# A change to a kernel

A Trainium2 kernel in raw Bass. Each change is traced through the code before it is run; then its result is given, and at the end why.

## The inputs

The reference program's inputs, by name, type and shape:

~~~text
L0_attn_x: float32 [16, 256, 128]
L0_attn_Wq: float32 [128, 128]
L0_attn_bq: float32 [128]
L0_attn_Wk: float32 [128, 128]
L0_attn_bk: float32 [128]
L0_attn_Wv: float32 [128, 128]
L0_attn_bv: float32 [128]
L0_attn_Wo: float32 [128, 128]
L0_attn_bo: float32 [128]
L0_ffn_gate_w: float32 [32, 128]
L0_ffn_gate_bias: float32 [32]
L0_ffn_expert_gate: float32 [32, 64, 128]
L0_ffn_expert_up: float32 [32, 64, 128]
L0_ffn_expert_down: float32 [32, 128, 64]
L0_ffn_shared_gate: float32 [128, 128]
L0_ffn_shared_up: float32 [128, 128]
L0_ffn_shared_down: float32 [128, 128]
~~~

## The kernel

This version passes the check below. Parts that the changes do not touch are left out, as marked.

~~~python
import concourse.bass as bass
from concourse import mybir
from contextlib import ExitStack
TOKENS, DIM = 4096, 128
SEQ, HEADS, HEAD_DIM = 256, 16, 8
EXPERTS, INTER = 32, 64
EXPERT_GROUPS, TOP_K, TOP_GROUPS = 4, 8, 2
ROUTED_SCALING = 2.5
LN_EPS = 1e-5
GROUP = 512
GROUPS = TOKENS // GROUP
TILES = GROUP // 128
SEQS = GROUP // SEQ
CHUNK = 64
CHUNKS = SEQ // CHUNK
QUADS = HEADS // 4
BLOCKS = EXPERTS * INTER // 128 + 1
ROUTED = BLOCKS - 1
PIECES = 4
PIECE = ROUTED // PIECES
SLOTS = BLOCKS
LAG = 4
RING = 4
EARLY_BLOCKS = 9
EARLY_COLS, LATE_COLS = slice(0, 128 * EARLY_BLOCKS), slice(128 * EARLY_BLOCKS, 128 * BLOCKS)
WARM = {"x1": 6, "x1T": 2, "up": 1, "weight": 4, "den": 3, "between": 2}
HALVES = (slice(0, GROUP // 2), slice(GROUP // 2, GROUP))
OUT_SLOTS = (7, 8)
FIRST_BLOCKS = (slice(0, 1), slice(1, 2), slice(2, 4))
POOL_LOWS = (9, 10, 11)
VECTOR_LOWS = BLOCKS - len(POOL_LOWS)
CONST_COLS = {"ident": 128, "block": 128, "tri": 64, "ones": 32, "lower": 16, "head": 4, "spread": 256}
def attention_moe_kernel(nc, xT_d, x_d, attn_w_d, attn_cols_d, bo_d, gate_bias_d,
                         up_d, down_d, const_d, out_d):
    F32, F32R = mybir.dt.float32, mybir.dt.float32r
    ALU = mybir.AluOpType
    ACT = mybir.ActivationFunctionType
    AX = mybir.AxisListType
    ctx = ExitStack()
    with ctx:
        def sb(name, shape, dt=F32):
            return ctx.enter_context(nc.sbuf_tensor(name, shape, dt))
        def sem(name):
            return ctx.enter_context(nc.semaphore(name))
# ... lines 45 to 90 left out
        NE = TILES * EXPERTS
        NG = TILES * EXPERT_GROUPS
# ... lines 93 to 101 left out
        weight_wide = sb("weight_wide", [128, 2 * PIECE, GROUP])
        units = [sb(f"units{i}", [128, GROUP]) for i in range(RING)]
# ... lines 104 to 114 left out
        weight_d = nc.dram_tensor("weight_d", (2, EXPERTS, GROUP), F32).ap()
        banks = [ctx.enter_context(nc.psum_tensor(f"bank{i}", [128, 512], F32)) for i in range(8)]
# ... lines 117 to 122 left out
        def score_bank(m, i):
            return (mid_banks + up_banks + [y_bank] + mid_banks)[i] if m == 0 else ([o_bank, work_bank] + mid_banks)[i % QUADS]
        def spread_banks(m):
            return (work_bank, y_bank) if m == 0 else mid_banks
# ... lines 127 to 134 left out
        gate_loaded, up_loaded, down_loaded, gate_split, up_split, down_split, setup_chain = (
            sem(n) for n in ("gate_loaded", "up_loaded", "down_loaded", "gate_split", "up_split", "down_split", "setup_chain"))
        bias_mm, bias_done, xT_loaded, q_proj = (sem(n) for n in ("bias_mm", "bias_done", "xT_loaded", "q_proj"))
        wqk_split, xT_hi_done, xT_lo_done = (sem(n) for n in ("wqk_split", "xT_hi_done", "xT_lo_done"))
        q_exp, k_proj, k_exp, q_masked, first_masked = (
            sem(n) for n in ("q_exp", "k_proj", "k_exp", "q_masked", "first_masked"))
        v_proj, v_copied, v_spread, kT_turned = (sem(n) for n in ("v_proj", "v_copied", "v_spread", "kT_turned"))
        kT_copied, kv_ready, kv_odd_ready, kv_copied, k_scanned = (
            sem(n) for n in ("kT_copied", "kv_ready", "kv_odd_ready", "kv_copied", "k_scanned"))
        qk_sum_done, scores_ready, probs_done, o_ready = (sem(n) for n in ("qk_sum_done", "scores_ready", "probs_done", "o_ready"))
        den_ready, den_copied, inv_done, inv_turned = (sem(n) for n in ("den_ready", "den_copied", "inv_done", "inv_turned"))
        inv_copied, attn_done, proj_ready, x_tok_loaded = (sem(n) for n in ("inv_copied", "attn_done", "proj_ready", "x_tok_loaded"))
        x_bias_done, resid_done, ln_chain, var1_done = (sem(n) for n in ("x_bias_done", "resid_done", "ln_chain", "var1_done"))
        rstd1_done, x1_done, x1_turned, x1T_copied = (sem(n) for n in ("rstd1_done", "x1_done", "x1_turned", "x1T_copied"))
        x1_hi_done, x1_lo_done, gate_ready, gate_exp, exp_turned = (
            sem(n) for n in ("x1_hi_done", "x1_lo_done", "gate_ready", "gate_exp", "exp_turned"))
        route_chain, weight_done, weight_turned, weightT_copied = (sem(n) for n in ("route_chain", "weight_done", "weight_turned", "weightT_copied"))
        weight_written, g_ready, u_ready, silu_done = (sem(n) for n in ("weight_written", "g_ready", "u_ready", "silu_done"))
        gated_done, hidden_done, down_done, y_copied = (sem(n) for n in ("gated_done", "hidden_done", "down_done", "y_copied"))
        hidden_hi_done, hidden_lo_done, pool_lo_done = (sem(n) for n in ("hidden_hi_done", "hidden_lo_done", "pool_lo_done"))
        y_turned, resid2_done, ln2_chain, var2_done = (sem(n) for n in ("y_turned", "resid2_done", "ln2_chain", "var2_done"))
        rstd2_done, neg_mean2_done, shift2_done = (sem(n) for n in ("rstd2_done", "neg_mean2_done", "shift2_done"))
        out_done, out_stored, last_done = (sem(n) for n in ("out_done", "out_stored", "last_done"))
        wide_loaded = [sem(f"wide_loaded{p}") for p in range(PIECES)]
        first_loaded = [sem(f"first_loaded{i}") for i in range(len(FIRST_BLOCKS))]
        def loads_of(p, groups):
            return 32 * (groups - 1 if p == 0 and groups > 0 else groups)
        def reached(count):
            return max(count, 0)
        def vector_lows(n):
            return n + 1 - sum(i <= n for i in POOL_LOWS)
        def ready_blocks(n, g):
            if g == 0 and n in (1, 2, 3):
                return ((), (0,), (1, 2))[n - 1]
            return (n - 1,) if n >= 1 else ()
        def block_at(n, g):
            return n if g < GROUPS - 1 else (n + 1) % BLOCKS
        def place(n, g):
            return (BLOCKS * g + n) % RING
        def schedule(slot):
            def steps(g, *slots, ffn=False, mid=False, front=False, tail=False):
                for n in slots:
                    slot(n, g, g % 2, ffn=ffn, mid=mid, front=front, tail=tail)
            steps(-2, *range(5, SLOTS), front=True)
            steps(-1, *range(7), mid=True)
            steps(-1, 5, 10, front=True)
            steps(-1, *range(7, 14), mid=True)
            steps(-1, 11, 12, 13, front=True)
            steps(0, 0, ffn=True)
            steps(-1, 14, front=True)
            steps(0, 1, ffn=True)
            steps(-1, 14, 16, mid=True)
            steps(0, 2, ffn=True)
            steps(-1, 15, 16, front=True)
            steps(0, 0, 1, 2, mid=True)
            steps(0, *range(3, SLOTS), ffn=True, mid=True, front=True)
            for g in range(1, GROUPS + 1):
                steps(g, *range(SLOTS), ffn=g < GROUPS, mid=g < GROUPS - 1, front=g < GROUPS - 2, tail=True)
        block = ctx.enter_context(nc.Block())
        @block.sync
        def _(sp):
            sp.dma_start(attn_w[:, :], attn_w_d).then_inc(w_attn_loaded, 16)
            sp.dma_start(attn_cols[:, :], attn_cols_d).then_inc(w_attn_loaded, 16)
            def slot(n, g, u, ffn, mid, front, tail):
                m, f = g + 1, g + 2
                if front and f > 0 and n == 5:
                    at = f * GROUP
                    sp.wait_ge(v_proj, reached(SEQS * f))
                    sp.sem_inc(apart, 1)
                    sp.dma_start(xT[:, :], xT_d[:, at:at + GROUP]).then_inc(xT_loaded, 16)
                if front and f > 0 and n == 12:
                    load_rows(f)
                    if f == 1:
                        sp.wait_ge(up_loaded, 16)
                        sp.sem_inc(apart, 1)
                        sp.dma_start(down_raw, down_d).then_inc(down_loaded, 16)
                if g == -2 and n == 5:
                    sp.dma_start(const[:, :], const_d).then_inc(const_loaded, 16)
                    sp.dma_start(row_bias[:, :], bo_d.partition_broadcast(128)).then_inc(const_loaded, 16)
                    sp.dma_start(gate_bias[:, :], gate_bias_d.partition_broadcast(128)).then_inc(const_loaded, 16)
                    load_rows(0)
                    sp.dma_start(gate_raw, up_d[:, 0:BLOCKS * 128]).then_inc(gate_loaded, 16)
                    sp.dma_start(up_raw, up_d[:, BLOCKS * 128:2 * BLOCKS * 128]).then_inc(up_loaded, 16)
                if g == GROUPS and n == 8:
                    for h, (done, count) in enumerate(((last_done, 1), (out_done, 2 * GROUPS - 1))):
                        tiles, at = slice(2 - 2 * h, 4 - 2 * h), (GROUPS - 1) * GROUP + 256 * (1 - h)
                        sp.wait_ge(done, count)
                        sp.sem_inc(apart, 1)
                        sp.dma_start(out_d[at:at + 256, :].rearrange("(a p) c -> p a c", p=128),
                                     out_sb[:, tiles, :]).then_inc(out_stored, 16)
                if tail and n == 8 and g < GROUPS:
                    t = g - 1
                    at = t * GROUP
                    sp.wait_ge(out_done, reached(2 * (t + 1)))
                    sp.sem_inc(apart, 1)
                    sp.dma_start(out_d[at:at + GROUP, :].rearrange("(a p) c -> p a c", p=128),
                                 out_sb[:, :, :]).then_inc(out_stored, 16)
                late = (5, 9) if g < GROUPS - 1 else (4, 7)
                if ffn and n in late:
                    load_wide(2 + late.index(n), g, u)
                if mid and n == 14:
                    for p in range(PIECES):
                        sp.wait_ge(wide_loaded[p], loads_of(p, m))
                        sp.sem_inc(apart, 1)
                    sp.wait_ge(weightT_copied, reached(m + 1))
                    sp.sem_inc(apart, 1)
                    sp.dma_start(weight_d[1 - u], weightT[:, :]).then_inc(weight_written, 16)
                if mid and n == 16:
                    if m == 0:
                        load_first()
                    else:
                        load_wide(0, m, 1 - u)
                if ffn and n == 2:
                    load_wide(1, g, u)
            def load_rows(m):
                sp.wait_ge(x_bias_done, reached(m))
                sp.sem_inc(apart, 1)
                sp.dma_start(x_tok[:, :, :], x_d[m * GROUP:(m + 1) * GROUP, :].rearrange("(a p) c -> p a c", p=128)
                             ).then_inc(x_tok_loaded, 16)
            def load_first():
                sp.wait_ge(weight_written, 16)
                sp.sem_inc(apart, 1)
                sp.wait_ge(gate_split, 3)
                sp.sem_inc(apart, 1)
                src = weight_d[0].rearrange("(b e) t -> e b t", e=2)
                for i, blocks in enumerate(FIRST_BLOCKS):
                    for e in range(2):
                        sp.dma_start(weight_wide[64 * e:64 * e + 64, blocks, :],
                                     src[e, blocks, :].partition_broadcast(64)).then_inc(first_loaded[i], 16)
            def load_wide(p, g, u):
                sp.wait_ge(weight_written, reached(16 * (g + 1)))
                sp.sem_inc(apart, 1)
                if g == 0:
                    sp.wait_ge(gate_split, 3)
                    sp.sem_inc(apart, 1)
                sp.wait_ge(hidden_done, reached(ROUTED * g + (1 if p == 1 else PIECE * (p - 1))))
                sp.sem_inc(apart, 1)
                src = weight_d[u].rearrange("(b e) t -> e b t", e=2)
                for e in range(2):
                    sp.dma_start(weight_wide[64 * e:64 * e + 64, PIECE * (p % 2):PIECE * (p % 2 + 1), :],
                                 src[e, PIECE * p:PIECE * (p + 1), :].partition_broadcast(64)
                                 ).then_inc(wide_loaded[p], 16)
            schedule(slot)
            sp.wait_ge(out_stored, 16 * (GROUPS + 1))
        @block.tensor
        def _(pe):
            def mm(out, lhsT, rhs, start=True, stop=True, **k):
                return nc.tensor.matmul(out, lhsT, rhs, start=start, stop=stop, **k)
            pe.wait_ge(setup_chain, 2)
            for _ in range(4):
                mm(y_bank[:, 0:256], unread[:, 0:128], unread[:, 128:384])
            pe.wait_ge(w_attn_loaded, 32)
            def up(n, g, u):
                if n == 0:
                    pe.wait_ge(x1_hi_done, reached(g + 1))
                    pe.wait_ge(x1_lo_done, reached(g + 1))
                if g == 0 and n in (0, EARLY_BLOCKS):
                    pe.wait_ge(gate_split, 2 if n == 0 else 3)
                    pe.wait_ge(up_split, 2 if n == 0 else 3)
                cols = slice(128 * block_at(n, g), 128 * block_at(n, g) + 128)
                for k, hi, lo, ready in ((2 * n, gate_hi, gate_lo, g_ready), (2 * n + 1, up_hi, up_lo, u_ready)):
                    before = k - 3
                    if before < 0:
                        before = {0: 2 * BLOCKS - 1, 1: 2 * BLOCKS - 3, 2: 2 * BLOCKS - 2}[k]
                        base = BLOCKS * (g - 1)
                    else:
                        base = BLOCKS * g
                    if before % 2:
                        pe.wait_ge(gated_done, reached(base + before // 2 + 1))
                    else:
                        pe.wait_ge(silu_done, reached(base + before // 2 + 1))
                    out = up_banks[k % 3][:, :]
                    mm(out, hi[:, cols], x1_hi[u][:, :], stop=False)
                    mm(out, hi[:, cols], x1_lo[u][:, :], start=False, stop=False)
                    mm(out, lo[:, cols], x1_hi[u][:, :], start=False).then_inc(ready, 1)
            def down(n, g):
                if n in POOL_LOWS:
                    pe.wait_ge(pool_lo_done, reached(len(POOL_LOWS) * g + POOL_LOWS.index(n) + 1))
                else:
                    pe.wait_ge(hidden_lo_done, reached(VECTOR_LOWS * g + vector_lows(n)))
                if g == 0 and n == 0:
                    pe.wait_ge(down_split, 2)
                if n == 0:
                    pe.wait_ge(y_copied, reached(g))
                cols, h = slice(128 * block_at(n, g), 128 * block_at(n, g) + 128), place(n, g)
                mm(y_bank[:, :], down_hi[:, cols], hidden_hi[h][:, :], start=n == 0, stop=False)
                mm(y_bank[:, :], down_hi[:, cols], hidden_lo[h][:, :], start=False, stop=False)
                mm(y_bank[:, :], down_lo[:, cols], hidden_hi[h][:, :], start=False, stop=n == BLOCKS - 1
                   ).then_inc(down_done, 1)
            def keep_warm(count):
                for _ in range(count):
                    mm(y_bank[:, 0:256], wqT, attn_w[:, 0:256])
            def scores(m, b, quads):
                for c in range(CHUNKS):
                    t = slice(b * SEQ + c * CHUNK, b * SEQ + (c + 1) * CHUNK)
                    for half in range(2):
                        for q in quads:
                            rows = slice(32 * q, 32 * q + 32)
                            last = mm(score_bank(m, QUADS * b + q)[64 * half:64 * half + 64, 128 * c:128 * c + 128],
                                      kT[rows, t], q_heads[rows, half:4:2, t])
                            if c == CHUNKS - 1 and half == 1:
                                last.then_inc(scores_ready, 1)
            def between_chunks(m, b):
                if b == 0:
                    pe.wait_ge(k_exp, reached(m + 1))
                    pe.wait_ge(q_exp, reached(m + 1))
                    pe.wait_ge(kv_copied, reached(SEQS * (m + 1)))
                    if m > 0:
                        pe.wait_ge(probs_done, SEQS * QUADS * m + QUADS + 1)
                for c in range(CHUNKS - 1):
                    t = slice(b * SEQ + (c + 1) * CHUNK, (b + 1) * SEQ)
                    mm(o_bank[:, t], kv_blocks[:, b, c, :], qT[:, t], start=c == 0, stop=False,
                       skip_group_check=True)
# ... lines 348 to 359 left out
            def projection(f, bank, w, cols):
                if f < 2:
                    return mm(bank[:, :], w, xT[:, :])
                mm(bank[:, :], wqk_hi[:, cols], xT_hi[:, :], stop=False)
                mm(bank[:, :], wqk_hi[:, cols], xT_lo[:, :], start=False, stop=False)
                return mm(bank[:, :], wqk_lo[:, cols], xT_hi[:, :], start=False)
            def turn_exponentials(m):
                pe.wait_ge(gate_exp, reached(m + 1))
                nc.tensor.transpose(exp_neg, exp_negT[:, :], ident).then_inc(exp_turned, 1)
            def slot(n, g, u, ffn, mid, front, tail):
                m, f = g + 1, g + 2
                if tail and n == 0:
                    down(BLOCKS - LAG, g - 1)
                if ffn and g == 0 and n in (1, 2):
                    keep_warm(WARM["up"])
                if ffn:
                    up(n, g, u)
                if tail and 0 < n < LAG:
                    down(BLOCKS - LAG + n, g - 1)
                if mid and n == 10:
                    if m == 0:
                        keep_warm(WARM["x1T"])
                    pe.wait_ge(x1T_copied, reached(m + 1))
                    pe.wait_ge(x1_done, reached(m + 1))
                    for i in range(TILES):
                        last = mm(mid_banks[0][EXPERTS * i:EXPERTS * (i + 1), 0:128],
                                  gate_wT, x1T[:, 128 * i:128 * i + 128])
                    last.then_inc(gate_ready, 1)
                if ffn and n >= LAG:
                    down(n - LAG, g)
                if mid and not front and n == (10 if m == 0 else 11):
                    turn_exponentials(m)
                if tail and n == 4:
                    t = g - 1
                    pe.wait_ge(kv_copied, reached(SEQS * min(t + 3, GROUPS)))
                    pe.wait_ge(y_copied, reached(t + 1))
                    if mid:
                        pe.wait_ge(probs_done, SEQS * QUADS * m + QUADS + 2)
                    for i in range(TILES):
                        if t == GROUPS - 1 and i == TILES // 2:
                            pe.wait_ge(y_copied, GROUPS + 1)
                        bank = o_bank if t == GROUPS - 1 and i >= TILES // 2 else work_bank
                        last = nc.tensor.transpose(bank[:, 128 * i:128 * i + 128],
                                                   yT[:, 128 * i:128 * i + 128], ident)
                        if i == TILES - 1 or t == GROUPS - 1 and i == TILES // 2 - 1:
                            last.then_inc(y_turned, 1)
                if mid and n == 0:
# ... lines 407 to 430 left out
                if mid and n == 3:
                    between_chunks(m, 1)
                if mid and n == (3 if m == 0 else 4):
                    pe.wait_ge(inv_done, reached(m + 1))
                    pe.wait_ge(probs_done, reached(SEQS * QUADS * m + (6 if m == 0 else SEQS * QUADS)))
                    for i in range(2):
                        for half in range(2):
# ... lines 438 to 440 left out
                            if i == 1:
                                last.then_inc(inv_turned, 1)
                if mid and n == 3:
                    within_chunks(m, 1)
                if mid and n == 6:
                    pe.wait_ge(attn_done, reached(m + 1))
                    for i in range(TILES):
                        last = mm(mid_banks[0][:, 128 * i:128 * i + 128], attnT[:, 128 * i:128 * i + 128], woT)
                    last.then_inc(proj_ready, 1)
                if mid and n == 9:
                    if m == 0:
                        keep_warm(WARM["x1"])
                    pe.wait_ge(x1_done, reached(m + 1))
                    pe.wait_ge(inv_copied, reached(m + 1))
                    for i in range(TILES):
                        last = nc.tensor.transpose(mid_banks[1][:, 128 * i:128 * i + 128],
                                                   x1[1 - u][:, i, :], ident)
                    last.then_inc(x1_turned, 1)
                if front and n == 10:
# ... lines 460 to 497 left out
                if front and n == 14:
                    pe.wait_ge(v_copied, reached(SEQS * (f + 1)))
                    pe.wait_ge(kT_copied, reached(SEQS * (f + 1)))
                    for b, c in ((0, 0), (0, 1), (0, 2), (1, 1), (1, 0), (1, 2)):
                        rows, i = slice(64 * (c % 2), 64 * (c % 2) + 64), 2 * b + c // 2
                        at = 128 * b if c % 2 else SEQ * b + 64 * c
                        last = mm(seq_banks[c % 2][:, at:at + 128], k_tok[rows, i, :], v_tok[rows, i, :])
                        if (b, c) in ((1, 1), (1, 2)):
                            last.then_inc(kv_ready if c == 2 else kv_odd_ready, 1)
                if mid and n == 14:
                    if m == 0:
                        keep_warm(WARM["weight"])
                    pe.wait_ge(weight_done, reached(m + 1))
                    pe.wait_ge(x1_hi_done, reached(m + 1))
                    for i in range(TILES):
                        last = nc.tensor.transpose(mid_banks[1][0:EXPERTS, 128 * i:128 * i + 128],
                                                   weight[:, EXPERTS * i:EXPERTS * (i + 1)], ident)
                    last.then_inc(weight_turned, 1)
                if front and n == 16:
                    if f == 0:
                        pe.wait_ge(bias_done, 1)
                        pe.wait_ge(first_masked, 1)
                    else:
                        pe.wait_ge(kv_copied, SEQS * (f + 1))
                        pe.wait_ge(weightT_copied, f)
# ... lines 523 to 530 left out
        def _(act):
# ... lines 532 to 535 left out
            def masked_queries(f, *heads):
                act.wait_ge(q_exp, reached(f + 1))
                act.wait_ge(const_loaded, 48)
                for j in heads:
                    last = nc.scalar.activation(q_heads[:, j, :], qT[:, :], ACT.Copy, scale=in_quad[:, j:j + 1])
                if 3 in heads:
                    last.then_inc(q_masked, 1)
            def high_part(n, g):
                if block_at(n, g) == 0:
                    act.wait_ge(gated_done, reached(BLOCKS * g + n + 1))
                else:
                    act.wait_ge(hidden_done, reached(ROUTED * g + block_at(n, g)))
                act.wait_ge(down_done, reached(BLOCKS * g + n - RING + 1))
                nc.scalar.activation(hidden_hi[place(n, g)][:, :], units[place(n, g)][:, :], ACT.Copy
                                     ).then_inc(hidden_hi_done, 1)
            def slot(n, g, u, ffn, mid, front, tail):
                m, f = g + 1, g + 2
                if tail and n == 4:
                    t = g - 1
                    act.wait_ge(down_done, reached(BLOCKS * (t + 1)))
                    act.wait_ge(y_turned, reached(t))
                    for c in (HALVES if t == GROUPS - 1 else (slice(0, GROUP),)):
                        nc.scalar.activation(yT[:, c], y_bank[:, c], ACT.Copy).then_inc(y_copied, 1)
                if ffn:
                    act.wait_ge(g_ready, reached(BLOCKS * g + n + 1))
                    in_group, before = divmod(BLOCKS * g + n - RING, BLOCKS)
                    if before in POOL_LOWS:
                        act.wait_ge(pool_lo_done, reached(len(POOL_LOWS) * in_group + POOL_LOWS.index(before) + 1))
                    else:
                        act.wait_ge(hidden_lo_done, reached(VECTOR_LOWS * in_group + vector_lows(before)))
                    nc.scalar.activation(units[place(n, g)][:, :], up_banks[2 * n % 3][:, :], ACT.Silu
                                         ).then_inc(silu_done, 1)
                if mid and n == 4:
                    act.wait_ge(inv_turned, reached(2 * (m + 1)))
                    act.wait_ge(attn_done, reached(m))
                    for half in range(2):
                        last = nc.scalar.activation(inv_denT[:, 256 * half:256 * half + 256],
                                                    spread_banks(m)[half][:, 0:256], ACT.Copy)
                    last.then_inc(inv_copied, 1)
                if mid and n == 9:
                    act.wait_ge(x1_turned, reached(m + 1))
                    act.wait_ge(gate_ready, reached(m))
                    act.wait_ge(x1_lo_done, reached(m))
                    nc.scalar.activation(x1T[:, :], mid_banks[1][:, :], ACT.Copy).then_inc(x1T_copied, 1)
                    act.wait_ge(u_ready, reached(BLOCKS * (m - 1) + 1))
                    nc.scalar.activation(x1_hi[1 - u][:, :], mid_banks[1][:, :], ACT.Copy
                                         ).then_inc(x1_hi_done, 1)
                if mid and n == 10:
                    act.wait_ge(gate_ready, reached(m + 1))
                    act.wait_ge(exp_turned, reached(m))
                    nc.scalar.activation(exp_negT[:, :], mid_banks[0][:, 0:NE], ACT.Exp, scale=-1.0
                                         ).then_inc(gate_exp, 1)
                if front and n == 10:
                    act.wait_ge(k_proj, reached(f + 1))
                    act.wait_ge(o_ready, reached(f))
                    act.wait_ge(kT_turned, reached(SEQS * f))
                    act.wait_ge(k_scanned, reached(SEQS * f))
# ... lines 593 to 622 left out
                    for half in range(2):
                        for odd in range(2):
                            rows, dims = slice(64 * half, 64 * half + 64), slice(HEAD_DIM * half, HEAD_DIM * (half + 1))
                            first = (b * CHUNKS + 2 * odd) * QUADS
                            last = nc.scalar.activation(
                                v_pair[rows, first:first + 2 * QUADS, 0:4:3, dims],
                                v_tok[64 * odd:64 * odd + 64, 2 * b:2 * b + 2, :].rearrange(
                                    "p i (q j d) -> p (i q) j d", j=2, d=16)[:, :, :, dims], ACT.Copy)
                    last.then_inc(v_spread, 1)
                if mid and n == 14:
                    act.wait_ge(weight_turned, reached(m + 1))
                    act.wait_ge(weight_written, reached(16 * m))
                    nc.scalar.activation(weightT[:, :], mid_banks[1][0:EXPERTS, :], ACT.Copy
                                         ).then_inc(weightT_copied, 1)
                if tail and n == 0:
                    high_part(BLOCKS - 1, g - 1)
                if mid and n == 0:
                    act.wait_ge(den_ready, reached(m + 1))
                    act.wait_ge(inv_done, reached(m))
                    nc.scalar.activation(den_cols[:, :], work_bank[:, 0:128], ACT.Copy).then_inc(den_copied, 1)
                if ffn:
                    for b in ready_blocks(n, g):
                        high_part(b, g)
                if tail and n in OUT_SLOTS and (g < GROUPS or n == OUT_SLOTS[0]):
                    t = g - 1
                    act.wait_ge(shift2_done, reached(t + 1))
# ... lines 649 to 670 left out
        def _(dve):
            V = nc.vector
# ... lines 673 to 677 left out
            def rows_bias():
                dve.wait_ge(const_loaded, 48)
                dve.wait_ge(bias_mm, 1)
                V.tensor_tensor(row_bias[:, :], mid_banks[0][:, 0:DIM], row_bias[:, :], ALU.add
                                ).then_inc(bias_done, 1)
            def low_part(n, g):
                dve.wait_ge(hidden_hi_done, reached(BLOCKS * g + n + 1))
                V.tensor_tensor(hidden_lo[place(n, g)][:, :], units[place(n, g)][:, :],
                                hidden_hi[place(n, g)][:, :].bitcast(F32), ALU.subtract).then_inc(hidden_lo_done, 1)
            def masked_probs(m, pair):
                for i in (2 * pair, 2 * pair + 1):
                    b, q = divmod(i, QUADS)
                    dve.wait_ge(scores_ready, reached(SEQS * QUADS * m + i + 1))
                    if i == 0:
                        dve.wait_ge(o_ready, reached(m))
                    V.tensor_tensor(probs[:, b, q, :, :, :].rearrange("p c j s -> p (c j) s"),
                                    score_bank(m, i)[:, :].rearrange("p (c s) -> p c s", s=CHUNK),
                                    tri.unsqueeze(1).to_broadcast([128, 2 * CHUNKS, CHUNK]), ALU.mult
                                    ).then_inc(probs_done, 1)
            NORM_LINKS = 2
            def norm_stats(rows, st, mv, var, chain, base, done):
                for i in range(TILES):
                    last = V.bn_stats(st[:, i, :], rows[:, i, :])
                last.then_inc(chain, 1)
                dve.wait_ge(chain, reached(base + 1))
                dve.sem_inc(apart, 1)
                for i in range(TILES):
                    last = V.bn_aggr(mv[:, i, :], st[:, i, :])
                last.then_inc(chain, 1)
                dve.wait_ge(chain, reached(base + NORM_LINKS))
                V.tensor_scalar(var[:, :], mv[:, :, 1], LN_EPS, None, ALU.add).then_inc(done, 1)
            def normalise(dst, rows, mv, rstd, done):
                for i in range(TILES):
                    last = V.tensor_scalar(dst[:, i, :], rows[:, i, :], mv[:, i, 0:1], rstd[:, i:i + 1],
                                           ALU.subtract, ALU.mult)
                last.then_inc(done, 1)
            ROUTE_LINKS = 15
            def by_tile(a):
                return a.rearrange("p (a e) -> p a e", a=TILES)
            def by_group(a):
                return a.rearrange("p (k e) -> p k e", k=NG)
            def linked(ins, m, number):
                ins.then_inc(route_chain, 1)
                dve.wait_ge(route_chain, reached(ROUTE_LINKS * m + number))
                dve.sem_inc(apart, 1)
            def expert_scores(m):
                dve.wait_ge(exp_turned, reached(m + 1))
                linked(V.tensor_scalar(exp_neg, exp_neg, 1.0, None, ALU.add), m, 1)
                linked(V.reciprocal(score, exp_neg), m, 2)
                linked(V.tensor_tensor(by_tile(choice[:, :]), by_tile(score),
                                       gate_bias[:, :].unsqueeze(1).to_broadcast([128, TILES, EXPERTS]), ALU.add), m, 3)
            def group_tops(m):
                for k in range(NG):
                    last = V.max(top_of_group[:, k, :], by_group(choice[:, :])[:, k, :])
                linked(last, m, 4)
            def masked_experts(m):
                V.tensor_reduce(group_score, top_of_group[:, :, 0:2], AX.X, ALU.add)
                linked(V.tensor_reduce(own_score[:, :], top_of_group[:, :, 0:2], AX.X, ALU.add), m, 5)
                own = own_score[:, :].unsqueeze(2).to_broadcast([128, NG, EXPERT_GROUPS])
                other = group_score.rearrange("p (a h) -> p a h", a=TILES).unsqueeze(2).to_broadcast(
                    [128, TILES, EXPERT_GROUPS, EXPERT_GROUPS])
                own4 = own.rearrange("p (a h) k -> p a h k", a=TILES)
                four = lambda a: a.rearrange("p (a h) k -> p a h k", a=TILES)
                greater, equal = ahead[:, :, 0, :], ahead[:, :, 1, :]
                V.tensor_tensor(four(greater), other, own4, ALU.is_gt)
                linked(V.tensor_tensor(four(equal), other, own4, ALU.is_equal), m, 6)
                linked(V.tensor_tensor(four(equal), four(equal),
                                       lower.rearrange("p (h k) -> p h k", k=EXPERT_GROUPS).unsqueeze(1).to_broadcast(
                                           [128, TILES, EXPERT_GROUPS, EXPERT_GROUPS]), ALU.mult), m, 7)
                linked(V.tensor_reduce(group_rank, ahead[:, :, :, :].rearrange("p k t h -> p k (t h)"),
                                       AX.X, ALU.add), m, 8)
                linked(V.scalar_tensor_tensor(
                    by_group(masked[:, :]), group_rank.unsqueeze(2).to_broadcast([128, NG, EXPERTS // EXPERT_GROUPS]),
                    float(TOP_GROUPS), by_group(choice[:, :]), ALU.is_lt, ALU.mult), m, 9)
            def expert_weights(m):
                for i in range(TILES):
                    last = V.max(top_vals[:, i, :], by_tile(masked[:, :])[:, i, :])
                linked(last, m, 10)
                for i in range(TILES):
                    last = V.match_replace(out=by_tile(replaced[:, :])[:, i, :], in_to_replace=top_vals[:, i, :],
                                           in_values=by_tile(masked[:, :])[:, i, :], imm_value=-3.0e38)
                linked(last, m, 11)
                dve.wait_ge(weight_turned, reached(m))
                linked(V.scalar_tensor_tensor(weight[:, :], replaced[:, :], -2.0e38, score, ALU.is_lt, ALU.mult), m, 12)
                linked(V.tensor_reduce(weight_sum, by_tile(weight[:, :]), AX.X, ALU.add), m, 13)
                linked(V.tensor_scalar(weight_sum, weight_sum, 1e-20, 1.0 / ROUTED_SCALING,
                                       ALU.add, ALU.mult), m, 14)
                linked(V.reciprocal(weight_sum, weight_sum), m, 15)
                V.tensor_tensor(by_tile(weight[:, :]), by_tile(weight[:, :]),
                                weight_sum.unsqueeze(2).to_broadcast([128, TILES, EXPERTS]), ALU.mult
                                ).then_inc(weight_done, 1)
            def masked_states(f):
                dve.wait_ge(o_ready, reached(f))
                dve.wait_ge(kv_odd_ready, reached(f + 1))
                V.tensor_tensor(kv_blocks[:, :, 1, :],
                                seq_banks[1][:, 0:SEQS * 128].rearrange("p (b d) -> p b d", d=128),
                                block_mask.unsqueeze(1).to_broadcast([128, SEQS, 128]), ALU.mult
                                ).then_inc(kv_copied, 1)
                dve.wait_ge(kv_ready, reached(f + 1))
                V.tensor_tensor(kv_blocks[:, :, 0:3:2, :],
                                seq_banks[0][:, :].rearrange("p (b c d) -> p b c d", b=SEQS, d=128),
                                block_mask.unsqueeze(1).unsqueeze(1).to_broadcast([128, SEQS, 2, 128]), ALU.mult
                                ).then_inc(kv_copied, 1)
            def k_totals(f):
                dve.wait_ge(k_exp, reached(f + 1))
                dve.wait_ge(den_ready, reached(f))
                for b in range(SEQS):
                    k = kT[:, b * SEQ:(b + 1) * SEQ]
                    V.tensor_tensor_scan(k_sum[:, b * SEQ:(b + 1) * SEQ], k, k if f < 2 else route[:, 0:SEQ], 0.0, ALU.add, ALU.bypass
                                         ).then_inc(k_scanned, 1)
            def low_parts(n, g, ffn, tail):
                if tail and n == 0:
                    low_part(BLOCKS - 1, g - 1)
                if ffn:
                    for b in ready_blocks(n, g):
                        if b not in POOL_LOWS:
                            low_part(b, g)
            def last_rows(t, u):
# ... lines 796 to 814 left out
                V.tensor_scalar(var2[:, :], mean_var2[:, :, 1], LN_EPS, None, ALU.add).then_inc(var2_done, 1)
                V.tensor_scalar(neg_mean2[:, :], mean_var2[:, :, 0], -1.0, None, ALU.mult).then_inc(neg_mean2_done, 1)
                dve.wait_ge(rstd2_done, t + 1)
                for i in (2, 3):
                    last = V.tensor_scalar(out_sb[:, i, :], out_sb[:, i, :], mean_var2[:, i, 0:1], rstd2[:, i:i + 1],
                                           ALU.subtract, ALU.mult)
                last.then_inc(last_done, 1)
            def slot(n, g, u, ffn, mid, front, tail):
                m, f = g + 1, g + 2
                if ffn and g == 0 and n == 0:
                    masked_states(1)
                if ffn:
                    dve.wait_ge(u_ready, reached(BLOCKS * g + n + 1))
                    dve.wait_ge(silu_done, reached(BLOCKS * g + n + 1))
                    V.tensor_tensor(units[place(n, g)][:, :], up_banks[(2 * n + 1) % 3][:, :], units[place(n, g)][:, :], ALU.mult
                                    ).then_inc(gated_done, 1)
                if mid and n < 3:
                    masked_probs(m, 1 + n)
                if mid and n == (0 if m == 0 else 2):
                    dve.wait_ge(den_copied, reached(m + 1))
                    dve.wait_ge(inv_turned, reached(2 * m))
                    V.reciprocal(inv_den[:, :], den_cols[:, :]).then_inc(inv_done, 1)
                if tail and n == 4 and g < GROUPS:
                    t = g - 1
                    dve.wait_ge(y_turned, reached(t + 1))
                    dve.wait_ge(out_stored, reached(16 * t))
# ... lines 841 to 846 left out
                    norm_stats(out_sb, stats2, mean_var2, var2, ln2_chain, NORM_LINKS * t, var2_done)
                    V.tensor_scalar(neg_mean2[:, :], mean_var2[:, :, 0], -1.0, None, ALU.mult).then_inc(neg_mean2_done, 1)
                if g == GROUPS and n == 4:
                    last_rows(g - 1, 1 - u)
                if mid and n == 5:
                    dve.wait_ge(o_ready, reached(m + 1))
                    dve.wait_ge(inv_copied, reached(m + 1))
                    dve.wait_ge(proj_ready, reached(m))
                    V.tensor_tensor(attnT[:, :], o_bank[:, :], inv_denT[:, :], ALU.mult).then_inc(attn_done, 1)
                if mid and n == 6:
                    dve.wait_ge(proj_ready, reached(m + 1))
# ... lines 858 to 874 left out
                if front and f == 0 and n == 14:
                    rows_bias()
                    dve.wait_ge(q_exp, 1)
                    for j in range(2):
                        last = V.tensor_scalar(q_heads[:, j, :], qT[:, :], in_quad[:, j:j + 1], None, ALU.mult)
                    last.then_inc(first_masked, 1)
                if front and f == 0 and n == 15:
                    masked_states(f)
                if front and n == 16:
                    masked_probs(f, 0)
                if mid and n == 10:
                    expert_scores(m)
                    group_tops(m)
                if mid and n == 11:
                    masked_experts(m)
                if mid and n == 12:
                    expert_weights(m)
                low_parts(n, g, ffn, tail)
            schedule(slot)
        @block.gpsimd
        def _(pool):
            G = nc.gpsimd
            G.memset(v_pair[:, :, :, :], 0.0).then_inc(zeroed, 1)
            def rows_and_bias(m):
                pool.wait_ge(x_tok_loaded, reached(16 * (m + 1)))
                pool.wait_ge(resid_done, reached(m))
                pool.wait_ge(bias_done, 1)
                G.tensor_tensor(x_bias[:, :, :], x_tok[:, :, :],
                                row_bias[:, :].unsqueeze(1).to_broadcast([128, TILES, DIM]), ALU.add
                                ).then_inc(x_bias_done, 1)
            def weight_lows(low, raw, high, split, cols):
                pool.wait_ge(split, 1)
                G.tensor_tensor(low[:, cols], raw[:, cols], high[:, cols].bitcast(F32), ALU.subtract
                                ).then_inc(split, 1)
            def q_times_totals(f):
                pool.wait_ge(k_scanned, reached(SEQS * (f + 1)))
                pool.wait_ge(q_exp, reached(f + 1))
                G.tensor_tensor(k_sum[:, :], k_sum[:, :], qT[:, :], ALU.mult).then_inc(qk_sum_done, 1)
            def slot(n, g, u, ffn, mid, front, tail):
                m, f = g + 1, g + 2
                if ffn and block_at(n, g) > 0:
                    w = block_at(n, g) - 1
                    if g == 0 and w in (0, 1, 2):
                        pool.wait_ge(first_loaded[w], 32)
                    elif w % PIECE == 0:
                        pool.wait_ge(wide_loaded[w // PIECE], loads_of(w // PIECE, g + 1))
                    pool.wait_ge(gated_done, reached(BLOCKS * g + n + 1))
                    G.tensor_tensor(units[place(n, g)][:, :], units[place(n, g)][:, :],
                                    weight_wide[:, w % (2 * PIECE), :], ALU.mult
                                    ).then_inc(hidden_done, 1)
                if mid and m > 0 and n == 3:
                    rows_and_bias(m)
# ... lines 927 to 931 left out
                if tail and n == 5:
                    t = g - 1
                    pool.wait_ge(rstd2_done, reached(t + 1))
                    pool.wait_ge(neg_mean2_done, reached(t + 1))
                    G.tensor_tensor(shift2[:, :], neg_mean2[:, :], rstd2[:, :], ALU.mult).then_inc(shift2_done, 1)
                if mid and n == 6:
                    pool.wait_ge(setup_chain, 2)
                    pool.wait_ge(var1_done, reached(m + 1))
                    pool.wait_ge(x1_done, reached(m))
                    G.tensor_tensor(rstd1[:, :], var1[:, :], neg_half[:, :], ALU.pow).then_inc(rstd1_done, 1)
                if g == 0 and n == 7:
                    pool.wait_ge(wqk_split, 1)
                    G.tensor_tensor(wqk_lo[:, :], attn_w[:, 0:2 * DIM], wqk_hi[:, :].bitcast(F32), ALU.subtract
                                    ).then_inc(wqk_split, 1)
                if front and f > 1 and n == 8:
                    pool.wait_ge(xT_hi_done, f - 1)
                    G.tensor_tensor(xT_lo[:, :], xT[:, :], xT_hi[:, :].bitcast(F32), ALU.subtract).then_inc(xT_lo_done, 1)
                if mid and n == 9:
                    pool.wait_ge(x1T_copied, reached(m + 1))
                    pool.wait_ge(x1_hi_done, reached(m + 1))
                    pool.wait_ge(u_ready, reached(BLOCKS * (m - 1) + 1))
                    G.tensor_tensor(x1_lo[1 - u][:, :], x1T[:, :], x1_hi[1 - u][:, :].bitcast(F32), ALU.subtract
                                    ).then_inc(x1_lo_done, 1)
                if front and f != 1 and n == 15:
                    q_times_totals(f)
                if mid and m == 0 and n == 13:
                    q_times_totals(1)
                if ffn and n - 1 in POOL_LOWS:
                    pool.wait_ge(hidden_hi_done, reached(BLOCKS * g + n))
                    b = place(n - 1, g)
                    G.tensor_tensor(hidden_lo[b][:, :], units[b][:, :], hidden_hi[b][:, :].bitcast(F32), ALU.subtract
                                    ).then_inc(pool_lo_done, 1)
                if g == -2 and n == 16:
# ... lines 965 to 989 left out
def kernel(**inputs):
# ... lines 991 to 995 left out
    def up_layout(routed, shared):
        return np.concatenate([shared, routed.reshape(EXPERTS * INTER, DIM)], axis=0).T
    def down_layout(routed, shared):
        rows = np.concatenate([shared.T, routed.transpose(0, 2, 1).reshape(EXPERTS * INTER, DIM)], axis=0)
        return rows.reshape(BLOCKS, 128, DIM).transpose(1, 0, 2).reshape(128, BLOCKS * DIM)
# ... lines 1001 to 1016 left out
    args = [nc.dram_tensor(k, v.shape, F32, kind="ExternalInput").ap() for k, v in arrays.items()]
    out = nc.dram_tensor("out_dram", (TOKENS, DIM), F32, kind="ExternalOutput").ap()
# ... lines 1019 to 1022 left out
~~~

## The check

Each version is built for the chip and then run in the instruction-level simulator with its race detector on. The run must end, and the outputs must be finite and agree with the reference within bounds. A version can fail by a data race, a semaphore race, a deadlock, NaN or inf, wrong values, a read of memory that it has not written, or a refusal by the build. The simulator fills memory that was never written with NaN and refuses most reads of bytes that still belong to an earlier tile. The race detector takes semaphore waits and drains, with what follows from them, as order. Queue order serves between TensorE's matmuls and transposes, except in the row-tile case below; on another engine it does not order a compute instruction's write after an earlier compute instruction's read, whatever the distance. It also counts as data races, when nothing orders them, two engines on one PSUM bank and 32-partition quadrant, reads included; two matmuls from different row tiles of one tiling mode into one bank and quadrant; and two Pool instructions in which different Q7 cores both read or both write the same 16 partitions, the cores being counted from each operand's start partition. A wait on an engine's compute instruction covers its earlier compute instructions. Most reads of SBUF or PSUM bytes last written under another tensor's name are refused, padding included.

## Change 1, to the kernel above

~~~diff
--- before.py
+++ after.py
@@ -169,6 +169,10 @@
             return (n - 1,) if n >= 1 else ()
         def block_at(n, g):
             return n if g < GROUPS - 1 else (n + 1) % BLOCKS
+        def turned_at(m):
+            return 9 if m < GROUPS - 1 else 8
+        def weights_at(m):
+            return 14 if m < GROUPS - 1 else 15
         def place(n, g):
             return (BLOCKS * g + n) % RING
         def schedule(slot):
@@ -244,7 +248,9 @@
                         load_first()
                     else:
                         load_wide(0, m, 1 - u)
-                if ffn and n == 2:
+                    if m == GROUPS - 1:
+                        load_wide(1, m, 1 - u)
+                if ffn and n == 2 and g < GROUPS - 1:
                     load_wide(1, g, u)
             def load_rows(m):
                 sp.wait_ge(x_bias_done, reached(m))
@@ -267,7 +273,7 @@
                 if g == 0:
                     sp.wait_ge(gate_split, 3)
                     sp.sem_inc(apart, 1)
-                sp.wait_ge(hidden_done, reached(ROUTED * g + (1 if p == 1 else PIECE * (p - 1))))
+                sp.wait_ge(hidden_done, reached(ROUTED * g + (1 if p == 1 and g < GROUPS - 1 else PIECE * (p - 1))))
                 sp.sem_inc(apart, 1)
                 src = weight_d[u].rearrange("(b e) t -> e b t", e=2)
                 for e in range(2):
@@ -376,7 +382,7 @@
                     up(n, g, u)
                 if tail and 0 < n < LAG:
                     down(BLOCKS - LAG + n, g - 1)
-                if mid and n == 10:
+                if mid and n == turned_at(m) + 1:
                     if m == 0:
                         keep_warm(WARM["x1T"])
                     pe.wait_ge(x1T_copied, reached(m + 1))
@@ -387,7 +393,7 @@
                     last.then_inc(gate_ready, 1)
                 if ffn and n >= LAG:
                     down(n - LAG, g)
-                if mid and not front and n == (10 if m == 0 else 11):
+                if mid and not front and n == 10:
                     turn_exponentials(m)
                 if tail and n == 4:
                     t = g - 1
@@ -447,7 +453,7 @@
                     for i in range(TILES):
                         last = mm(mid_banks[0][:, 128 * i:128 * i + 128], attnT[:, 128 * i:128 * i + 128], woT)
                     last.then_inc(proj_ready, 1)
-                if mid and n == 9:
+                if mid and n == turned_at(m):
                     if m == 0:
                         keep_warm(WARM["x1"])
                     pe.wait_ge(x1_done, reached(m + 1))
@@ -504,7 +510,7 @@
                         last = mm(seq_banks[c % 2][:, at:at + 128], k_tok[rows, i, :], v_tok[rows, i, :])
                         if (b, c) in ((1, 1), (1, 2)):
                             last.then_inc(kv_ready if c == 2 else kv_odd_ready, 1)
-                if mid and n == 14:
+                if mid and n == weights_at(m):
                     if m == 0:
                         keep_warm(WARM["weight"])
                     pe.wait_ge(weight_done, reached(m + 1))
@@ -572,7 +578,7 @@
                         last = nc.scalar.activation(inv_denT[:, 256 * half:256 * half + 256],
                                                     spread_banks(m)[half][:, 0:256], ACT.Copy)
                     last.then_inc(inv_copied, 1)
-                if mid and n == 9:
+                if mid and n == turned_at(m):
                     act.wait_ge(x1_turned, reached(m + 1))
                     act.wait_ge(gate_ready, reached(m))
                     act.wait_ge(x1_lo_done, reached(m))
@@ -580,7 +586,7 @@
                     act.wait_ge(u_ready, reached(BLOCKS * (m - 1) + 1))
                     nc.scalar.activation(x1_hi[1 - u][:, :], mid_banks[1][:, :], ACT.Copy
                                          ).then_inc(x1_hi_done, 1)
-                if mid and n == 10:
+                if mid and n == turned_at(m) + 1:
                     act.wait_ge(gate_ready, reached(m + 1))
                     act.wait_ge(exp_turned, reached(m))
                     nc.scalar.activation(exp_negT[:, :], mid_banks[0][:, 0:NE], ACT.Exp, scale=-1.0
@@ -629,7 +635,7 @@
                                 v_tok[64 * odd:64 * odd + 64, 2 * b:2 * b + 2, :].rearrange(
                                     "p i (q j d) -> p (i q) j d", j=2, d=16)[:, :, :, dims], ACT.Copy)
                     last.then_inc(v_spread, 1)
-                if mid and n == 14:
+                if mid and n == weights_at(m):
                     act.wait_ge(weight_turned, reached(m + 1))
                     act.wait_ge(weight_written, reached(16 * m))
                     nc.scalar.activation(weightT[:, :], mid_banks[1][0:EXPERTS, :], ACT.Copy
@@ -749,7 +755,7 @@
                 linked(V.scalar_tensor_tensor(
                     by_group(masked[:, :]), group_rank.unsqueeze(2).to_broadcast([128, NG, EXPERTS // EXPERT_GROUPS]),
                     float(TOP_GROUPS), by_group(choice[:, :]), ALU.is_lt, ALU.mult), m, 9)
-            def expert_weights(m):
+            def chosen_experts(m):
                 for i in range(TILES):
                     last = V.max(top_vals[:, i, :], by_tile(masked[:, :])[:, i, :])
                 linked(last, m, 10)
@@ -757,6 +763,7 @@
                     last = V.match_replace(out=by_tile(replaced[:, :])[:, i, :], in_to_replace=top_vals[:, i, :],
                                            in_values=by_tile(masked[:, :])[:, i, :], imm_value=-3.0e38)
                 linked(last, m, 11)
+            def expert_weights(m):
                 dve.wait_ge(weight_turned, reached(m))
                 linked(V.scalar_tensor_tensor(weight[:, :], replaced[:, :], -2.0e38, score, ALU.is_lt, ALU.mult), m, 12)
                 linked(V.tensor_reduce(weight_sum, by_tile(weight[:, :]), AX.X, ALU.add), m, 13)
@@ -828,6 +835,11 @@
                     dve.wait_ge(silu_done, reached(BLOCKS * g + n + 1))
                     V.tensor_tensor(units[place(n, g)][:, :], up_banks[(2 * n + 1) % 3][:, :], units[place(n, g)][:, :], ALU.mult
                                     ).then_inc(gated_done, 1)
+                if g == GROUPS - 1 and block_at(n, g) == ROUTED:
+                    dve.wait_ge(wide_loaded[PIECES - 1], loads_of(PIECES - 1, GROUPS))
+                    dve.wait_ge(gated_done, BLOCKS * g + n + 1)
+                    V.tensor_tensor(units[place(n, g)][:, :], units[place(n, g)][:, :],
+                                    weight_wide[:, 2 * PIECE - 1, :], ALU.mult).then_inc(hidden_done, 1)
                 if mid and n < 3:
                     masked_probs(m, 1 + n)
                 if mid and n == (0 if m == 0 else 2):
@@ -884,10 +896,13 @@
                     masked_probs(f, 0)
                 if mid and n == 10:
                     expert_scores(m)
+                if mid and n == (10 if m < GROUPS - 1 else 11):
                     group_tops(m)
-                if mid and n == 11:
+                if mid and n == (11 if m < GROUPS - 1 else 12):
                     masked_experts(m)
-                if mid and n == 12:
+                if mid and n == (12 if m < GROUPS - 1 else 13):
+                    chosen_experts(m)
+                if mid and n == (12 if m < GROUPS - 1 else 14):
                     expert_weights(m)
                 low_parts(n, g, ffn, tail)
             schedule(slot)
@@ -912,7 +927,7 @@
                 G.tensor_tensor(k_sum[:, :], k_sum[:, :], qT[:, :], ALU.mult).then_inc(qk_sum_done, 1)
             def slot(n, g, u, ffn, mid, front, tail):
                 m, f = g + 1, g + 2
-                if ffn and block_at(n, g) > 0:
+                if ffn and block_at(n, g) > 0 and (g < GROUPS - 1 or block_at(n, g) < ROUTED):
                     w = block_at(n, g) - 1
                     if g == 0 and w in (0, 1, 2):
                         pool.wait_ge(first_loaded[w], 32)
@@ -946,7 +961,7 @@
                 if front and f > 1 and n == 8:
                     pool.wait_ge(xT_hi_done, f - 1)
                     G.tensor_tensor(xT_lo[:, :], xT[:, :], xT_hi[:, :].bitcast(F32), ALU.subtract).then_inc(xT_lo_done, 1)
-                if mid and n == 9:
+                if mid and n == turned_at(m):
                     pool.wait_ge(x1T_copied, reached(m + 1))
                     pool.wait_ge(x1_hi_done, reached(m + 1))
                     pool.wait_ge(u_ready, reached(BLOCKS * (m - 1) + 1))
~~~

### Trace

1. Hunks in order.
- New `turned_at(m)`: 9, or 8 at m = 7. New `weights_at(m)`: 14, or 15 at m = 7.
- Sync, mid n == 16: `load_wide(1, ...)` is added at m = 7, and the ffn n == 2 copy is dropped at g = 7. Touches weight_wide[4:8] and wide_loaded[1].
- `load_wide` threshold for p = 1 at g = 7 goes from 113 to 112 on hidden_done.
- PE: the x1 transposes (mid_banks[1]) and gate matmuls (mid_banks[0]) move to slots 8 and 9 for m = 7. `turn_exponentials` sits at n == 10 when not front. The weight transposes move to 15.
- ACT: x1T and x1_hi move to 8, exp_negT to 9, weightT to 15, all for m = 7.
- DVE: `expert_weights` is split and the routing is spread over slots 10 to 14 for m = 7.
- DVE: a new multiply of units by weight_wide[:, 7, :] for block 16 of g = 7, incrementing hidden_done.
- Pool: that same multiply is removed, and x1_lo moves to slot 8 for m = 7.

2. Does the early load of piece 1 overwrite live weights? At g = 6 and n = 16, m = 7 and 1 - u = 1, so u matches g = 7. The wait is 16 * 7 + 4 * 0 = 112. Pool's multiplies for w = 12..15 of g = 6 are increments 109..112, and these are the last readers of weight_wide[4:8]. The count covers them. weight_written >= 128 covers the DRAM source. wide_loaded[1] still totals 32 * 8 = 256, and its previous 224 was awaited in the sync branch `mid and n == 14`. No cycle forms: increment 112 needs piece 3 of g = 6, issued at n = 9, earlier on the same queue.

3. Pieces 2 and 3 of g = 7 wait for hidden_done 116 and 120. Piece 3 overwrites slots 4..7 after w = 4..7 are finished, at 112 + 8 = 120. The DVE multiply reads slot 7 after `wide_loaded[PIECES - 1]` >= `loads_of(3, 8)` = 256, so all eight pairs have landed. The Trainium skill says only a full count proves arrival, and 256 is the full total. The weight_wide read is ordered.

4. Do the earlier turns for m = 7 stall? Slot 8 on PE runs up(8), down(4), then the transposes, which wait x1_done >= 8. ACT issues silu(8) before waiting x1_turned. Pool's rstd1 is at slot 6. The DVE line that raises x1_done is in the part of slot left out. If it sits in slot 7 or 8, DVE needs only silu(8), which is already issued. PE slot 9 waits x1T_copied from ACT slot 8, and ACT slot 9 then reads mid_banks[0] after gate_ready. PE slot 10 turns exp_negT after gate_exp, and DVE slot 10 waits exp_turned. For m = 0, `not front and n == 10` gives the old slot. With front present (m = 1..6) the branch is not used, as before. No printed line makes a cycle.

5. Banks at the new times: mid_banks[1] was last read for m = 7 by ACT's inv_denT copy. x1_done follows attn_done, which waited inv_copied, and PE waits `inv_copied` itself. mid_banks[0] is rewritten by the gate matmuls after `x1_done`. The closing waits moved together with the instructions.

6. Routing at m = 7: every step keeps its `linked` wait, numbered 1 to 15 in the same order. `chosen_experts` ends with link 11 and `expert_weights` begins with link 12. weight_done comes in DVE slot 14. PE waits for it in slot 15, ACT copies in slot 15, and sync's wait weightT_copied >= 8 accepts the later slot. Nothing in that chain waits for a later DVE slot.

7. The new DVE multiply, at g = 7: block_at(15, 7) = 16 = ROUTED, so n = 15. Place is (119 + 15) % 4 = 2. It waits gated_done >= 135, DVE's own preceding product, so the same-engine read-after-write is covered. Operands are SBUF fp32 on VectorE, all starting at partition 0, which is legal.

8. Who increments hidden_done now? Pool gives 112 by the end of g = 6, then n = 0..14 (blocks 1..15) give 113..127. DVE gives one more for n = 15. ACT's `high_part` waits `ROUTED * g + block_at(n, g)`: n = 13 waits 126, n = 14 waits 127, n = 15 waits 128. Question: is Pool's n = 14 increment ordered before DVE's?

9. What DVE has waited for by then: u_ready >= 135 and silu_done >= 135, wide_loaded[3] >= 256, gated_done >= 135. On ACT, silu(15) is issued in slot 15 ahead of high_part(14). Before it came high_part(13) in slot 14, waiting hidden_done >= 126, which proves Pool's n = 13. silu(15)'s ring wait is on before = 11, `pool_lo_done`, a Pool instruction of slot 12. wide_loaded[3] proves hidden_done 120. DVE's low_part(13) in slot 14 proves hidden_hi for n = 13. PE's up(15) waits only gated_done and silu_done. None of these includes Pool's product for n = 14, which itself needs only gated_done >= 134 and data loaded earlier.

10. So with hidden_done at 126, two unordered increments are outstanding: Pool's for n = 14 and DVE's for n = 15. ACT's high_part(14) waits for 127, and either can meet it. If DVE's arrives first, ACT reads units[(119 + 14) % 4 = 1] while Pool is still multiplying it in place. Could low_part(14) order them? It comes at the end of DVE slot 15, after the new multiply, and it depends on high_part(14) itself. No line separates the two increments.

11. Likely timing: a PE slot holds nine 512-column matmuls, so Pool usually finishes n = 14 first and the values would come out right. Order by time is not order by waits, and the detector counts waits and drains. The wait for 128 needs both increments and is harmless. Sync's waits stop at 120, below the mixed range.

12. Forecast: loads, banks and routing chain close on printed waits. The one fault is the shared counter hidden_done, where the wait for 127 can be satisfied by increments from two engines. It is present on every schedule as an ordering fault, while the data race on units[1] needs DVE to win. A semaphore race is expected to be reported first.

Verdict before the run: it fails with a semaphore race (chance of passing: 7 in 100).

### Result

The version failed with a semaphore race.

~~~text
SemaphoreRace: DVE (I-7072) increments semaphore 166:hidden_done from 127 to 128 and is not ordered after Activation (I-5267)'s wait for it >= 127, which can be met by Pool (I-7631) (incremented it to 127) and also by this update: on hardware the wait may pass after either.
~~~

## Trying a fix

Step 10 found this: the message's Pool update to 127 is the product for n = 14, DVE's to 128 the new product for n = 15, and the wait is `high_part(14)`. DVE needs a wait for Pool's 127th increment before its own; one line keeps the product on DVE.

~~~diff
--- before.py
+++ after.py
@@ -839,4 +839,5 @@
                     dve.wait_ge(wide_loaded[PIECES - 1], loads_of(PIECES - 1, GROUPS))
                     dve.wait_ge(gated_done, BLOCKS * g + n + 1)
+                    dve.wait_ge(hidden_done, ROUTED * GROUPS - 1)
                     V.tensor_tensor(units[place(n, g)][:, :], units[place(n, g)][:, :],
                                     weight_wide[:, 2 * PIECE - 1, :], ALU.mult).then_inc(hidden_done, 1)
~~~

`ROUTED * GROUPS - 1` is 127, met only by Pool's increments, so DVE's update follows all that the waits for 126 and 127 count. Pool's n = 14 needs `gated_done` 134 from DVE slot 14, and its low parts in slots 10 to 12 need only earlier ACT work, so no cycle shows. The total stays 128. The remaining risk is a fault in left-out lines that the early stop hid, perhaps around the moved PSUM work; it weighs little. Chance of passing: 90 in 100.

The patched version passed the check.

The run confirms the added wait in the simulator; the patched version was not run on a chip. It shows no second fault behind the semaphore race. The patch cures the race but adds more order than the data needs: DVE's whole product for n = 15 now follows Pool's for n = 14, though they use `units[2]` and `units[1]`. That overlap is given up; the product stays on DVE.

## Why change 1 failed

An increment that a wait for at least a count did not count is safe when it is ordered after that wait, or after the increments that the wait counted. The message states that DVE's increment is not ordered after ACT's wait for 127, and step 9 finds no wait that orders it after Pool's increment to 127, so it is ordered after neither. Before the change, Pool alone raised `hidden_done`, and its increments followed one another.

A chip could be harmed. The Trainium skill's overview says the engines run in parallel and synchronize only through semaphores. If DVE finished first, ACT would read `units[1]` before Pool had scaled it.

The trace in hindsight. The forecast before the first run was right, and steps 8 to 10 decided it.

One side statement is false. Step 4 says "DVE needs only silu(8)", but the product also waits on `u_ready`, 17 * 6 + 9 = 111. PE issues up(8) before the transposes, so that wait makes no cycle.

Step 4 also rested on left-out lines for where `x1_done` is raised, and step 5 for its following DVE's last read of `mid_banks[0]`, so step 12's "close on printed waits" says too much for the banks. The patched version keeps those lines and passes, which settles both doubts for the simulator. Step 11's view that Pool usually finishes first is timing reasoning; the failing run's order agrees with it.

To carry over. When the last product of a counted series moves to another engine, list every wait on the shared semaphore at or below the new count, and check that the moved increment is ordered after each wait it could meet early, or after the increments which that wait counts; a wait for the full total counts every increment, so none can meet it early.
